# A change to a kernel

A Trainium2 kernel in raw Bass. Each change is traced through the code before it is run; then its result is given, and at the end why.

## The inputs

From the reference program:

~~~python
kernel_name = 'mk_gnn_resnorm_d1_gnn_r8_c74cbb'
_drawn_inputs = setup_inputs
def setup_inputs(seed: int=0):
    np.random.seed(seed)
    _w = jnp.asarray
    def _rec_inputs():
        import jax
        import jax.numpy as jnp
        _gk = jax.random.key(seed)
        x = -0.0003713 + 1 * jax.random.normal(jax.random.fold_in(_gk, 1), (6250, 256), jnp.float32)
        src = jax.random.randint(jax.random.fold_in(_gk, 2), (100000,), 0, 6250, jnp.int32)
        dst = jnp.minimum((6250 * jax.random.uniform(jax.random.fold_in(_gk, 3), (100000,)) ** 2.0).astype(jnp.int32), 49999)
        _o = jnp.argsort(dst, stable=True)
        src = src[_o]
        dst = dst[_o]
        edge_attr_64 = 0.000189758 + 1.00013 * jax.random.normal(jax.random.fold_in(_gk, 12), (100000, 64), jnp.float32)
        return (x, src, dst, edge_attr_64)
    x, src, dst, edge_attr_64 = _rec_inputs()
    def _L0_gnn_setup():
        import jax, jax.numpy as jnp
        import numpy as np
        N_NODES = 6250
        N_EDGES = 100000
        NODE_IN = 256
        EDGE_OUT = 64
        GLOBAL_IN = 128
        NODE_OUT = 256
        HIDDEN = 512
        N_GRAPHS = 64
        key = jax.random.key(seed)
        ks = jax.random.split(key, 8)
        x = jax.random.normal(ks[0], (N_NODES, NODE_IN), dtype=jnp.float32)
        edge_index = jax.random.randint(ks[1], (2, N_EDGES), 0, N_NODES, dtype=jnp.int64)
        edge_attr = jax.random.normal(ks[2], (N_EDGES, EDGE_OUT), dtype=jnp.float32)
        u = jax.random.normal(ks[3], (N_GRAPHS, GLOBAL_IN), dtype=jnp.float32)
        batch = jnp.sort(jax.random.randint(ks[4], (N_NODES,), 0, N_GRAPHS, dtype=jnp.int64))
        in_dim = NODE_IN + EDGE_OUT + GLOBAL_IN
        b1s = 1.0 / np.sqrt(in_dim)
        b2s = 1.0 / np.sqrt(HIDDEN)
        W1 = jax.random.uniform(ks[5], (in_dim, HIDDEN), dtype=jnp.float32, minval=-b1s, maxval=b1s)
        b1 = jnp.zeros((HIDDEN,), dtype=jnp.float32)
        W2 = jax.random.uniform(ks[6], (HIDDEN, NODE_OUT), dtype=jnp.float32, minval=-b2s, maxval=b2s)
        b2 = jnp.zeros((NODE_OUT,), dtype=jnp.float32)
        return {'x': x, 'edge_index': edge_index, 'edge_attr': edge_attr, 'u': u, 'batch': batch, 'W1': W1, 'b1': b1, 'W2': W2, 'b2': b2}
    _L0_gnn_all = _L0_gnn_setup()
    _L0_gnn_in = {k: v for k, v in _L0_gnn_all.items() if k in ('u', 'W1', 'b1', 'W2', 'b2')}
    del _L0_gnn_all
    return {'x': x, 'src': src, 'dst': dst, 'edge_attr_64': edge_attr_64, 'L0_gnn_u': _L0_gnn_in['u'], 'L0_gnn_W1': _L0_gnn_in['W1'], 'L0_gnn_b1': _L0_gnn_in['b1'], 'L0_gnn_W2': _L0_gnn_in['W2'], 'L0_gnn_b2': _L0_gnn_in['b2']}
def setup_inputs(seed=0):
    import zlib
    import numpy as np
    out = dict(_drawn_inputs(seed))
    spreads = {'L0_gnn_b1': (0.0, 0.1), 'L0_gnn_b2': (0.0, 0.1)}
    factors = {}
    for name, (base, spread) in spreads.items():
        noise = np.random.default_rng([zlib.crc32(name.encode()), seed]).standard_normal(out[name].shape)
        drawn = base * np.exp(spread * noise) if base else spread * noise
        out[name] = jnp.asarray(drawn.astype(out[name].dtype))
    for name, factor in factors.items():
        out[name] = (out[name] * factor).astype(out[name].dtype)
    return out
~~~

## The kernel

This version passes the check below. Parts that the changes do not touch are left out, as marked.

~~~python
from contextlib import ExitStack
import concourse.bass as bass
from concourse import mybir
F32 = mybir.dt.float32
F32R = mybir.dt.float32r
BF16 = mybir.dt.bfloat16
I16 = mybir.dt.int16
I32 = mybir.dt.int32
U32 = mybir.dt.uint32
U16 = mybir.dt.uint16
U8 = mybir.dt.uint8
ALU = mybir.AluOpType
ACT = mybir.ActivationFunctionType
AX = mybir.AxisListType
P = 128
NODES, DIM = 6250, 256
EDGES, FEAT = 100000, 64
HID = 512
EPS = 1e-5
NP = 125
COLS = NODES // NP
BUCKETS = COLS // 2
ROW = FEAT + 1
XPART = 112
KX = DIM // P
KH = HID // P
FULL = EDGES // P
PART_ROWS = EDGES - FULL * P
BT = 3
CB = 6
CT = BT * CB
PITCH = [FEAT + 2 * h for h in range(3)]
PLANE_AT = CT * PITCH[1]
EDGE_COLS = 2 * PLANE_AT + CT * PITCH[2]
CHUNKS = -(-(FULL + 1) // CT)
TILES = CHUNKS * CT
BATCHES = CHUNKS * CB
HALF_S = CB // 2
HALF_C = CHUNKS // 2
GROUP = 4
SLOTS = GROUP
assert (BT * P + BUCKETS * (GROUP - 1)) // GROUP <= P
MOST_GROUPS = (BT * P + BUCKETS * (GROUP - 1)) // GROUP
PLANE = FEAT + 2
PART = 3 * PLANE
NODE = PLANE + FEAT
GROW = SLOTS * PART
LAST_EDGES = [sum(P if t < FULL - (CHUNKS - 1) * CT else PART_ROWS if t == FULL - (CHUNKS - 1) * CT else 0
                  for t in range(s, CT, CB)) for s in range(CB)]
MOST_ROWS = (CHUNKS - 1) * CB * MOST_GROUPS + sum((n + BUCKETS * (GROUP - 1)) // GROUP for n in LAST_EDGES)
SUPERS = (MOST_ROWS + BUCKETS * (P - 1)) // P
SUPER_PAIRS = -(-SUPERS // 2)
ZERO_SUPER = 2 * SUPER_PAIRS
TRASH = (ZERO_SUPER + 2) * P
TRASH_SLOTS = CB
ZTRASH = TRASH + TRASH_SLOTS * P
CLEARS = BUCKETS + 1
SORT_ROWS = ZTRASH + CLEARS * P
SPARE = P - MOST_GROUPS
SPARE_FROM = MOST_GROUPS // 32 * 32
SUPER_COLS = -(-SUPERS // P)
PLACES = SLOTS * MOST_GROUPS
PERM = -(-(BT * PLACES + SPARE) // 4) * 4
OWN = 1024
assert MOST_GROUPS * GROUP < OWN
E1 = BUCKETS + 1
SOON = 12
MAGIC = 12582912.0
CLEAR_BATCHES = BATCHES - SOON
CLEAR_LAST = CLEARS * P - (SPARE - 1) * CLEAR_BATCHES
assert 0 < CLEAR_LAST <= CLEAR_BATCHES
FAR = 1.0e6
FAR_ROW = 65000.0
BIN = BUCKETS * CT
TILE_BIN = BUCKETS * CB
BANK_COLS = 512 // ROW
PAIR_BANKS = -(-BUCKETS // BANK_COLS)
BANKS = 2 * PAIR_BANKS
PSUM_BUFS = 3
PAIR_BUFS = 8
HOT_BUFS = 4
BODY = 2 * PAIR_BUFS
UNUSED = 512 - (BUCKETS - (PAIR_BANKS - 1) * BANK_COLS) * ROW
FILLERS = 17
SUP_TURNS = SUPER_PAIRS // PAIR_BUFS
PLACES_AT_ONCE = 4
assert 2 * SUPER_PAIRS - SUP_TURNS * BODY <= PLACES_AT_ONCE
ACT_SLOT = SLOTS - 1
ACT_OF = 4
ACT_TURN = BODY // ACT_OF * (ACT_OF - 1)
def act_slots(k):
    return k // ACT_OF * (ACT_OF - 1) + min(k % ACT_OF, ACT_OF - 1)
TURN = 3
TURNS = CHUNKS // TURN
assert CHUNKS == TURNS * TURN + 2
X_FIRST = 4
X_PAIRS = (COLS - X_FIRST) // 2
X_HALVES = 2 * X_PAIRS
NX = 2 * NP
WHERE_CHUNK = 30
assert CHUNKS % 2 == 0 and X_HALVES == CHUNKS + 2 and X_FIRST % 2 == 0
LOOK = 12
LOOKS = -(-(BATCHES - SOON) // LOOK)
assert LOOKS + 3 <= CHUNKS and LOOK <= SOON
X_COLS = 10
X_PIECES = COLS // X_COLS
X_PIECE = X_COLS * DIM
B2_AHEAD = 3
Z_BUFS = 3
assert X_PIECES * X_COLS == COLS and X_COLS % 2 == 0 and X_COLS // 2 >= B2_AHEAD
STEPS = COLS // 2
PAIR = 10
PAIRS = STEPS // PAIR
NW = 2 * NP
def build(nc, x, src, attr, u, w1, b1, w2, b2, out):
    sorted_rows = nc.dram_tensor("sorted_rows", [SORT_ROWS, GROW], BF16, kind="Internal").ap()
    first_d = nc.dram_tensor("first_d", [BATCHES, E1], U8, kind="Internal").ap()
    jump_d = nc.dram_tensor("jump_d", [BATCHES, E1], U16, kind="Internal").ap()
    clear_d = nc.dram_tensor("clear_d", [CLEARS * P], U32, kind="Internal").ap()
    where_d = nc.dram_tensor("where_d", [2, SUPER_COLS * P], I32, kind="Internal").ap()
    src_main = src[0:FULL * P].rearrange("(p t) -> p t", p=P)
    attr_main = attr[0:FULL * P, :].rearrange("(p t) f -> p (t f)", p=P)
    x_v = x.rearrange("(p c) d -> p (c d)", p=NP)
    out_v = out.rearrange("(p c) d -> p (c d)", p=NP)
    ctx = ExitStack()
    edge_ctx = ExitStack()
    with ctx:
        def sb(name, shape, dt=F32):
            return ctx.enter_context(nc.sbuf_tensor(name, shape, dt))
        def edge_sb(name, shape, dt=F32):
            return edge_ctx.enter_context(nc.sbuf_tensor(name, shape, dt))
        def pb(name, shape, dt=F32):
            return ctx.enter_context(nc.psum_tensor(name, shape, dt))
        def sem(name):
            return ctx.enter_context(nc.semaphore(name))
        where_row = sb("where_row", [1, 2 * SUPER_COLS * P], I32)
        ident = sb("ident", [P, P])
        b2_all = sb("b2_all", [P, DIM])
        eps_col = sb("eps_col", [P, 1])
        node_of = sb("node_of", [P, 2 * P], I16)
        pre = sb("pre", [P, COLS * HID // P * NP])
        stats = sb("stats", [P, 2, 2, 6])
        mv = sb("mv", [P, 2, 2, 2])
        std = sb("std", [P, 2, 2])
        rstd = sb("rstd", [P, 2, 2])
        shift = sb("shift", [P, 2, 2])
        rcount = sb("rcount", [P, COLS])
        zeros = sb("zeros", [P, P], BF16)
        weights_z = sb("weights_z", [P, HID + KH * DIM])
        w1e_raw = weights_z[:, KH * DIM:KH * DIM + HID]
        w2_raw = weights_z[:, 0:KH * DIM]
# ... lines 152 to 202 left out
        def plane(a, h):
            return attr_buf[a][:, h * PLANE_AT:h * PLANE_AT + CT * PITCH[h]].rearrange("p (t f) -> p t f", f=PITCH[h])
        def parts(a, t):
            halves = attr_buf[a][:, :].bitcast(BF16)
            return bass.AP(halves.tensor, 2 * t * FEAT + 1,
                           [list(halves.ap[0]), [2 * (PLANE_AT + 2 * t), 3], [2, PLANE]])
        H_AT = (COLS * KH * NP * 4 - CHUNKS * BIN * 2) // 4
        in_bucket = pre[:, H_AT:COLS * KH * NP].bitcast(BF16)
        def scratch(at, n):
            return perm_all[:, at * TILES:at * TILES + n]
# ... lines 213 to 217 left out
        bucket = payload_all[:, 0:TILES // 2].bitcast(BF16)
        assert 5 * TILES <= CB * PERM // 2 and TILES <= CB * GROW
        EARLY = X_FIRST * KH * NP
        def early(at, n):
            return pre[:, EARLY + at:EARLY + at + n]
# ... lines 223 to 226 left out
        jumps = pre[:, jumps_at:jumps_at + BATCHES * E1 // 2].bitcast(U16)
        assert all((c + X_FIRST + 1) * KH * NP <= jumps_at + (SOON + (c - 1) * LOOK) * E1 // 2 for c in range(1, LOOKS + 1))
        assert (LOOKS + X_FIRST + 1) * KH * NP <= H_AT - BATCHES * E1 // 4
        w1x = early(HID + X_FIRST * DIM, KX * HID)
        xt_first = [early(HID + X_FIRST * DIM + KX * HID + d * KX * NP, KX * NP) for d in range(X_FIRST)]
        made_at = EARLY + HID + X_FIRST * DIM + KX * HID + X_FIRST * KX * NP
        def making(at, n):
            return pre[:, made_at + at:made_at + at + n]
# ... lines 235 to 237 left out
        row_of = making(TILE_BIN + 3 * CB * E1, CB * (1 + E1)).rearrange("p (s b) -> p s b", s=CB)
        assert made_at + TILE_BIN + 3 * CB * E1 + CB * (1 + E1) <= jumps_at
        assert MOST_GROUPS < 256 and SORT_ROWS < FAR_ROW < 65536
        xs = sb("xs", [P, COLS * DIM])
        z = [weights_z[:, b * 2 * DIM:(b + 1) * 2 * DIM] for b in range(Z_BUFS)]
        assert Z_BUFS * 2 * DIM == HID + KH * DIM
        w2r = [sb(f"w2_{part}", [P, KH * DIM], F32R) for part in ("high", "low")]
        w1er = [sb(f"w1e_{part}", [P, HID], F32R) for part in ("high", "low")]
        h_ctx = ExitStack()
        sup_pair = [h_ctx.enter_context(nc.sbuf_tensor(f"sup{k}", [P, 2, SLOTS, PART], BF16)) for k in range(PAIR_BUFS)]
        sup = [sup_pair[k // 2][:, k % 2, :, :] for k in range(BODY)]
        onehot = [h_ctx.enter_context(nc.sbuf_tensor(f"onehot{k}", [P, SLOTS, 2 * P], BF16)) for k in range(HOT_BUFS)]
        apart = [h_ctx.enter_context(nc.sbuf_tensor(f"apart{k}", [P, 2 * P], BF16)) for k in range(2)]
        h_ctx.close()
        means = sb("means", [P, COLS * FEAT])
        mean_parts = [sb(f"mean_parts{b}", [P, 2 * 2, 2, FEAT], F32R) for b in range(2)]
        aggt = [sb(f"aggt{b}", [P, NW], F32R) for b in range(2)]
        h_r = [[sb(f"h{b}_{part}", [P, KH * NW], F32R) for part in ("high", "low")] for b in range(2)]
        place_in = [sup[k][:, :, NODE:NODE + 2].bitcast(F32) for k in range(BODY)]
        ps = pb("ps", [P, 8 * 512])
        def bank(k, n=512, at=0):
            return ps[:, k * 512 + at:k * 512 + at + n]
# ... lines 260 to 290 left out
        s_zrow = sem("s_zrow")
        s_zidx = sem("s_zidx")
        s_supers = sem("s_supers")
        s_lookup = sem("s_lookup")
        s_where = sem("s_where")
        s_where_out = sem("s_where_out")
        s_where_in = sem("s_where_in")
        s_zero_super = sem("s_zero_super")
        s_clear_out = sem("s_clear_out")
        s_clear_in = sem("s_clear_in")
        s_w = sem("s_w")
        s_b1 = sem("s_b1")
        s_b2 = sem("s_b2")
        s_bias_p = sem("s_bias_p")
        s_bias = sem("s_bias")
        s_attr = [sem(f"s_attr{a}") for a in range(TURN)]
        s_rest = sem("s_rest")
        s_low = sem("s_low")
        s_aux = sem("s_aux")
        s_rank_p = sem("s_rank_p")
        s_pos = sem("s_pos")
        s_perm = sem("s_perm")
        s_off = sem("s_off")
        s_last_perm = sem("s_last_perm")
        s_sorted = sem("s_sorted")
# ... lines 316 to 322 left out
        s_xt_lo = sem("s_xt_lo")
        s_left_p = sem("s_left_p")
        s_xt_p = sem("s_xt_p")
        s_xt = sem("s_xt")
        s_pre_p = sem("s_pre_p")
        s_pre = sem("s_pre")
        s_sup = [sem(f"s_sup{k}") for k in range(PAIR_BUFS)]
        s_hot = [sem(f"s_hot{k}") for k in range(HOT_BUFS)]
        s_apart = sem("s_apart")
        s_added = sem("s_added")
        s_table = sem("s_table")
        s_xs = [sem(f"s_xs{k}") for k in range(X_PIECES)]
        s_xb = sem("s_xb")
        s_own_act = sem("s_own_act")
        s_own_dve = sem("s_own_dve")
        s_w2 = sem("s_w2")
        s_rc = sem("s_rc")
        s_agg = sem("s_agg")
        s_aggt_p = sem("s_aggt_p")
        s_aggt = sem("s_aggt")
        s_mean_hi = sem("s_mean_hi")
        s_mean_lo = sem("s_mean_lo")
        s_h_p = sem("s_h_p")
        s_hsum = sem("s_hsum")
        s_h = sem("s_h")
# ... lines 348 to 360 left out
        PSUM_FREE = PSUM_BUFS
        PERM_FREE = CB
        CONSTS = 18 + SLOTS
        SUP_FREE = BODY
        block = ctx.enter_context(nc.Block())
        @block.sync
        def _(sp):
# ... lines 368 to 372 left out
            def load_attr(a, c):
                sp.dma_start(attr_buf[a][:, 0:CT * FEAT], attr_main[:, bass.ds(c * (CT * FEAT), CT * FEAT)]
                             ).then_inc(s_attr[a], 16)
            def load_x(p):
                at = (X_FIRST + 2 * p) * DIM
                for lo, hi in ((0, XPART), (XPART, NP)):
                    sp.dma_start(x_stage[lo:hi, :], x_v[lo:hi, at:at + 2 * DIM]).then_inc(s_x, 16)
            sp.dma_start(w1x.rearrange("p (k n) -> p k n", n=HID), w1[0:DIM, :].rearrange("(k p) n -> p k n", p=P)
                         ).then_inc(s_first_x, 16)
            for lo, hi in ((0, XPART), (XPART, NP)):
                sp.dma_start(x_first[lo:hi, :], x_v[lo:hi, 0:X_FIRST * DIM]).then_inc(s_first_x, 16)
            sp.dma_start(w1u, w1[DIM + FEAT:DIM + FEAT + P, :]).then_inc(s_w, 16)
            with nc.allow_non_contiguous_dma(reason="a vector down the partitions"):
                sp.dma_start(u_col[:, :], u[0, :].rearrange("(p o) -> p o", o=1)).then_inc(s_w, 16)
                sp.dma_start(b1_col[:, :], b1.rearrange("(k p) -> p k", p=P)).then_inc(s_b1, 16)
            for a in range(TURN):
                load_attr(a, a)
            sp.dma_start(b2_all[:, :], b2.partition_broadcast(P)).then_inc(s_b2, 16)
            load_x(0)
            sp.wait_ge(s_clear, 1)
            for k in range(2):
                sp.dma_start(sorted_rows[(ZERO_SUPER + k) * P:(ZERO_SUPER + k + 1) * P, :], zero_rows[:, :]
                             ).then_inc(s_zero_super, 16)
            sp.wait_ge(s_place, 2)
            sp.dma_start(first_d.rearrange("(c s) b -> c (s b)", s=CB),
                         first_u[0:CHUNKS, :, :].rearrange("c s b -> c (s b)")).then_inc(s_place_out, 16)
            sp.wait_ge(s_place, 3)
            sp.dma_start(jump_d.rearrange("(c s) b -> c (s b)", s=CB),
                         jump[0:CHUNKS, :, :].rearrange("c s b -> c (s b)")).then_inc(s_place_out, 16)
            sp.wait_ge(s_place_out, 2 * 16)
            first_row = first_d.rearrange("j b -> (j b)")
            jump_row = jump_d.rearrange("j b -> (j b)")
            for k, (lo, hi) in enumerate(((0, SOON * E1), (SOON * E1, BATCHES * E1))):
                sp.dma_start(first[:, lo:hi], first_row[lo:hi].partition_broadcast(P)).then_inc(s_place_in[k], 16)
                sp.dma_start(jumps[:, lo:hi], jump_row[lo:hi].partition_broadcast(P)).then_inc(s_place_in[k], 16)
            sp.wait_ge(s_zidx, 1)
            sp.dma_start(clear_d.rearrange("(p b) -> p b", p=P), zidx[:, :]).then_inc(s_clear_out, 16)
            sp.wait_ge(s_clear_out, 16)
            whole = (SPARE - 1) * CLEAR_BATCHES
            sp.dma_start(idx[MOST_GROUPS:P - 1, SOON:BATCHES],
                         clear_d[0:whole].rearrange("(p j) -> p j", p=SPARE - 1)).then_inc(s_clear_in, 16)
            sp.dma_start(idx[P - 1:P, SOON:SOON + CLEAR_LAST], clear_d[whole:CLEARS * P].unsqueeze(0)
                         ).then_inc(s_clear_in, 16)
            sp.dma_start(idx[P - 1:P, SOON + CLEAR_LAST:BATCHES], trash_i[P - 1:P, SOON + CLEAR_LAST:BATCHES].bitcast(U32)
                         ).then_inc(s_clear_in, 16)
            def next_pair(p):
                sp.wait_ge(s_xt_p, X_FIRST + p)
                load_x(p)
            def next_chunk(c):
                sp.wait_ge(s_sorted, (c - TURN) * CB + CB + PERM_FREE)
                load_attr(c % TURN, c)
                if c == 3:
                    next_pair(1)
                if c >= 4 and c % 2 == 0:
                    next_pair(c // 2)
            for c in range(TURN, TURNS * TURN):
                next_chunk(c)
                m = c // TURN
                if c % TURN == TURN - 1 and 3 <= m < 5:
                    half = m - 3
                    sp.dma_start(w1e_raw[half * FEAT:(half + 1) * FEAT, :], w1[DIM:DIM + FEAT, :]).then_inc(s_w2, 16)
                if c % TURN == TURN - 1 and 5 <= m < 5 + KH:
                    k = m - 5
                    sp.dma_start(w2_raw[:, k * DIM:(k + 1) * DIM], w2[k * P:(k + 1) * P, :]).then_inc(s_w2, 16)
# ... lines 437 to 448 left out
            sp.wait_ge(s_where_out, 16)
            sp.dma_start(where_row[:, :], where_d.rearrange("w i -> (w i)").unsqueeze(0)).then_inc(s_where_in, 16)
            next_pair(X_PAIRS - 1)
            sp.wait_ge(s_where_in, 16)
            row_regs = [sp.alloc_register(f"row_reg{k}") for k in range(PAIR_BUFS)]
            def find_rows(m, count=PAIR_BUFS):
                sp.load(row_regs[0:count], where_row[0:1, bass.ds(m * PAIR_BUFS + SUPER_COLS * P, count)])
            def super_turn(m, count=PAIR_BUFS, found=False):
                if not found:
                    find_rows(m, count)
                for k in range(count):
                    at = sp.snap(row_regs[k], min_val=0, max_val=ZERO_SUPER * P)
                    sp.wait_ge(s_added, m * BODY + (2 * k + 2))
                    sp.dma_start(sup_pair[k][:, :, :, :].rearrange("p s r w -> p s (r w)"),
                                 sorted_rows[bass.ds(at, 2 * P), :].rearrange("(s p) w -> p s w", p=P)
                                 ).then_inc(s_sup[k], 16)
            find_rows(0)
            sp.wait_ge(s_zero_super, 2 * 16)
            for s in range(CB):
                sp.wait_ge(s_sent[s], 16 * CHUNKS)
            super_turn(0, found=True)
            with sp.Fori(1, SUP_TURNS) as m:
                super_turn(m)
            super_turn(SUP_TURNS, SUPER_PAIRS - SUP_TURNS * PAIR_BUFS)
            sp.wait_ge(s_pre, COLS + 1)
            for k in range(X_PIECES):
                for lo, hi in ((0, XPART), (XPART, NP)):
                    sp.dma_start(xs[lo:hi, k * X_PIECE:(k + 1) * X_PIECE], x_v[lo:hi, k * X_PIECE:(k + 1) * X_PIECE]
                                 ).then_inc(s_xs[k], 16)
            def store_step(g, b):
                sp.wait_ge(s_out, g * 2 + 2)
                for lo, hi in ((0, XPART), (XPART, NP)):
                    sp.dma_start(out_v[lo:hi, bass.ds(g * (2 * DIM), 2 * DIM)],
                                 z[b][lo:hi, :]).then_inc(s_store[b], 16)
            for g in range(STEPS):
                store_step(g, g % Z_BUFS)
            for b in range(Z_BUFS):
                sp.wait_ge(s_store[b], 32 * ((STEPS - b - 1) // Z_BUFS + 2))
        @block.gpsimd
        def _(pool):
            nc.gpsimd.memset(src_i[:, FULL:TILES], 0).then_inc(s_fill, 1)
# ... lines 490 to 564 left out
            for n in range(BATCHES):
# ... lines 566 to 568 left out
                if n == SOON:
                    pool.wait_ge(s_clear_in, 3 * 16)
                    pool.wait_ge(s_idx, 2)
                if n > SOON and (n - SOON) % LOOK == 0:
                    pool.wait_ge(s_idx, 2 + (n - SOON) // LOOK)
                pool.wait_ge(s_pay, n + 1 + PSUM_FREE)
                pool.indirect_dma_start(
                    out=sorted_rows, out_offset=bass.IndirectOffsetOnAxis(ap=idx[:, n:n + 1], axis=0),
                    in_=payload[s][:, :], in_offset=None).then_inc(s_sent[s], 16)
            pool.wait_ge(s_w2, (2 + KH) * 16)
            for high, whole in ((w1er[0], w1e_raw[:, :]), (w2r[0], w2_raw[:, :])):
                nc.gpsimd.tensor_copy(high[:, :], whole).then_inc(s_w_hi, 1)
            nc.gpsimd.memset(w1er[1][:, :].bitcast(F32), 0.0).then_inc(s_w_hi, 1)
            for n, (low, whole, high) in enumerate(((w1er[1][0:FEAT, :], w1e_raw[0:FEAT, :], w1er[0][0:FEAT, :]),
                                                    (w2r[1][:, :], w2_raw[:, :], w2r[0][:, :]))):
                pool.wait_ge(s_w_hi, 3)
                nc.gpsimd.tensor_tensor(low, whole, high.bitcast(F32), ALU.subtract).then_inc(s_w_lo, 1)
            pool.wait_ge(s_b2, 16)
            def add_b2(g):
                if g % (X_COLS // 2) == 0:
                    pool.wait_ge(s_xs[g // (X_COLS // 2)], 2 * 16)
                for c in range(2 * g, 2 * g + 2):
                    column_x = xs[0:NP, c * DIM:(c + 1) * DIM]
                    nc.gpsimd.tensor_tensor(column_x, column_x, b2_all[0:NP, :], ALU.add).then_inc(s_xb, 1)
            for g in range(B2_AHEAD):
                add_b2(g)
            def low_hidden(g, b):
                for c in range(2):
                    at, end = c * KH * NP, (c + 1) * KH * NP
                    pool.wait_ge(s_relu, g * 2 + c + 1)
                    nc.gpsimd.tensor_tensor(h_r[b][1][:, at:end], pre[:, g * KH * NW + at:g * KH * NW + end],
                                            h_r[b][0][:, at:end].bitcast(F32), ALU.subtract).then_inc(s_h_lo, 1)
            pool.sem_inc(s_h_lo, 4)
            for g in range(STEPS):
                low_hidden(g, g % 2)
                if g + B2_AHEAD < STEPS:
                    add_b2(g + B2_AHEAD)
        @block.scalar
        def _(act):
            act.sem_inc(s_pay, PSUM_FREE)
            def node_column(a, c):
                nc.scalar.copy(plane(a, 1)[:, :, FEAT + 1:FEAT + 2], node_at[:, bass.ds(c * CT, CT)].unsqueeze(2)
                               ).then_inc(s_aux, 1)
            def evacuate(c, s, first=False):
                if not first:
                    act.wait_ge(s_sent[s], c * 16)
                act.wait_ge(s_sorted, c * CB + (s + 1 + PERM_FREE))
                nc.scalar.copy(payload[s][0:MOST_GROUPS, :].rearrange("p (r w) -> p r w", w=PART),
                               slots_p[s % PSUM_BUFS][0:MOST_GROUPS]).then_inc(s_pay, 1)
            def find_last_places(c):
                act.wait_ge(s_pos, c + 1)
                act.wait_ge(s_last_perm, c)
                nc.scalar.activation(off_place[:, :], place_of[:, :], ACT.Abs, scale=-1.0,
                                     bias=pos[:, bass.ds(c * CT + (CT - 1), 1)]).then_inc(s_off, 1)
                act.wait_ge(s_off, c + 1)
                act.wait_ge(s_sorted, c * CB + CB)
                nc.scalar.activation(perm[CB - 1][:, (BT - 1) * PLACES:BT * PLACES], off_place[:, :], ACT.Relu, scale=-1.0,
                                     bias=1.0).then_inc(s_last_perm, 1)
            def save_xt(d, b=0):
                act.wait_ge(s_xt_p, d + 1)
                nc.scalar.copy(xt_first[d], xt_p[b]).then_inc(s_xt, 1)
            def save_high(p):
                act.wait_ge(s_xt_p, X_FIRST + p + 1)
                nc.scalar.copy(xt[0][:, :], pair_p).then_inc(s_xt_hi, 1)
            def save_low(p):
                act.wait_ge(s_left_p, p + 1)
                nc.scalar.copy(xt[1][:, :], pair_p).then_inc(s_xt_lo, 1)
            def save_half(h, b=0):
                p, q = h // 2, h % 2
                act.wait_ge(s_pre_p, X_FIRST + h + 2)
                both = pre[:, (X_FIRST + 2 * p) * KH * NP:(X_FIRST + 2 * p + 2) * KH * NP].rearrange(
                    "p (c k n) -> p k c n", c=2, n=NP)
                for k in range(2):
                    last = nc.scalar.activation(both[:, 2 * q + k, :, :],
                                                pre_p[b][:, k * NX:(k + 1) * NX].rearrange("p (c n) -> p c n", n=NP),
                                                ACT.Identity, bias=hid_bias[:, 2 * q + k:2 * q + k + 1])
                last.then_inc(s_pre, 1)
            def save_pre(d, b=0):
                act.wait_ge(s_pre_p, d + 2)
                act.sem_inc(s_own_act, 1)
                for k in range(KH):
                    last = nc.scalar.activation(pre[:, bass.ds(d * (KH * NP) + k * NP, NP)], pre_p[b][:, k * NP:(k + 1) * NP],
                                                ACT.Identity, bias=hid_bias[:, k:k + 1])
                last.then_inc(s_pre, 1)
            def chunk(c, a, first=False, ahead=True):
                for s in range(CB):
# ... lines 655 to 663 left out
                    evacuate(c, s, first)
                    if s == CB - 2 and c == 0:
                        save_low(0)
                    if s == 0:
                        find_last_places(c)
                    if s == 1 and ahead:
                        node_column((a + 1) % TURN, c + 1)
                if c == 0:
# ... lines 672 to 714 left out
            def save_aggt(g, b):
                act.wait_ge(s_aggt_p, g + (1 + PAIR))
                act.wait_ge(s_h_p, g + 1)
                nc.scalar.copy(aggt[b][:, :], aggt_p[b]).then_inc(s_aggt, 1)
            def relu(g, b):
                act.wait_ge(s_hsum, g * 2 + (2 + 4))
                act.wait_ge(s_y, g + 1)
                act.sem_inc(s_own_act, 1)
                nc.scalar.activation(h_r[b][0][:, :], pre[:, bass.ds(g * (KH * NW), KH * NW)], ACT.Relu).then_inc(s_h, 1)
                act.wait_ge(s_h, g + 1)
                act.sem_inc(s_own_act, 1)
                for c in range(2):
                    half = pre[:, bass.ds(g * (KH * NW) + c * (KH * NP), KH * NP)]
                    nc.scalar.activation(half, half, ACT.Relu).then_inc(s_relu, 1)
            def deviation(g, b):
                act.wait_ge(s_mv, g * 2 + 2)
                nc.scalar.activation(std[0:NP, b, :], mv[0:NP, b, :, 1], ACT.Sqrt,
                                     bias=eps_col[0:NP, :]).then_inc(s_std, 1)
            def normalize(g, b):
                act.wait_ge(s_shift, g + 1)
                whole = z[g % Z_BUFS]
                for c in range(2):
                    nc.scalar.activation(whole[0:NP, c * DIM:(c + 1) * DIM], whole[0:NP, c * DIM:(c + 1) * DIM],
                                         ACT.Identity, scale=rstd[0:NP, b, c:c + 1],
                                         bias=shift[0:NP, b, c:c + 1]).then_inc(s_out, 1)
            def step(g, b, left=STEPS):
                deviation(g, b)
                if left > 3:
                    save_aggt(g + 3, 1 - b)
                if left > 2:
                    relu(g + 2, b)
                normalize(g, b)
# ... lines 747 to 750 left out
            relu(1, 1)
            for g in range(STEPS):
                step(g, g % 2, STEPS - g)
        @block.tensor
        def _(pe):
            pe.sem_inc(s_sorted, PERM_FREE)
            pe.sem_inc(s_pre, 1)
            def transpose_x(d, x_rows, b=0):
                for k in range(KX):
                    last = nc.tensor.transpose(xt_p[b][:, k * NP:(k + 1) * NP], x_rows[:, k * P:(k + 1) * P],
                                               ident[0:NP, 0:NP])
                last.then_inc(s_xt_p, 1)
            def first_layer_x(d):
                pe.wait_ge(s_xt, d + 1)
                pe.wait_ge(s_pre, d + 1)
                for k in range(KH):
                    for c in range(KX):
                        last = nc.tensor.matmul(pre_p[0][:, k * NP:(k + 1) * NP],
                                                w1x[:, c * HID + k * P:c * HID + (k + 1) * P],
                                                xt_first[d][:, c * NP:(c + 1) * NP], start=(c == 0), stop=(c == KX - 1))
                last.then_inc(s_pre_p, 1)
            def transpose_pair(p):
                pe.wait_ge(s_x, p * 32 + 32)
                for k in range(KX):
                    for c in range(2):
                        last = nc.tensor.matmul(pair_p[:, (2 * k + c) * NP:(2 * k + c + 1) * NP],
                                                x_stage[0:NP, c * DIM + k * P:c * DIM + (k + 1) * P], ident[0:NP, 0:NP],
                                                is_transpose=True, start=(k == c == 0), stop=(k == c == 1))
                last.then_inc(s_xt_p, 1)
            def subtract_high(p):
                pe.wait_ge(s_xt_hi, p + 1)
                nc.tensor.matmul(pair_p, minus[:, :], xt[0][:, :], start=False, stop=True, skip_group_check=True
                                 ).then_inc(s_left_p, 1)
# ... lines 784 to 796 left out
            def keep_going(n):
                for k in range(n):
                    nc.tensor.matmul(bank(3), ones[:, :], ones[:, 0:1].to_broadcast([P, 512]), start=True, stop=True)
            pe.wait_ge(s_const, 1)
            keep_going(24)
            def transpose_first(d):
                transpose_x(d, x_first[0:NP, d * DIM:(d + 1) * DIM], d // (X_FIRST - 1))
# ... lines 804 to 811 left out
            def count(c):
                return nc.tensor.matmul(count_p[0:CHUNKS, :], one_chunk[:, CHUNKS - 1 - c:2 * CHUNKS - 1 - c],
                                        in_bucket[:, c * BIN:(c + 1) * BIN], start=(c == 0), stop=(c == CHUNKS - 1))
# ... lines 815 to 830 left out
            for k in range(CB - 1):
                last = nc.tensor.matmul(
                    before_p[0:CHUNKS, k + 1:CB, :], ones[0:CHUNKS, 0:CHUNKS],
                    groups_b[0:CHUNKS, k, :].unsqueeze(1).to_broadcast([CHUNKS, CB - 1 - k, BUCKETS]),
                    start=False, stop=(k == CB - 2))
            last.then_inc(s_prefix, 1)
            transpose_first(3)
            def rank(c):
                hots = in_bucket[:, bass.ds(c * BIN, BIN)]
                nc.tensor.matmul(rank_p, tri[:, :], hots, start=True, stop=False)
                for t in range(1, BT):
                    nc.tensor.matmul(rank_p[:, t * TILE_BIN:BIN], ones[:, :], hots[:, 0:(BT - t) * TILE_BIN],
                                     start=False, stop=False)
                begin = first_b[:, :, :].rearrange("c b s -> c (b s)").unsqueeze(1).to_broadcast([P, BT, TILE_BIN])
                nc.tensor.matmul(rank_p.rearrange("p (t n) -> p t n", t=BT),
                                 group_size[:, bass.ds(c, 1)].to_broadcast([P, P]), begin,
                                 start=False, stop=True).then_inc(s_rank_p, 1)
# ... lines 848 to 902 left out
            def clear_table(k):
                nc.tensor.matmul(table_p[k], zeros[:, :], zeros[:, 0:1].to_broadcast([P, table_p[k].shape[1]]),
                                 start=True, stop=False)
# ... lines 906 to 910 left out
            clear_table(0)
            pe.wait_ge(s_pre, COLS)
            clear_table(BANKS - 1)
            pe.wait_ge(s_pre, COLS + 1)
            clear_table(1)
            pe.wait_ge(s_where_in, 16)
            table_regs = [pe.alloc_register(f"table_reg{k}") for k in range(BODY)]
            last_regs = [pe.alloc_register(f"last_reg{k}") for k in range(PLACES_AT_ONCE)]
            def find_tables(regs, at):
                pe.load(regs, where_row[0:1, bass.ds(at, PLACES_AT_ONCE)])
# ... lines 921 to 953 left out
            def transpose_means(g, b):
                if g >= 2:
                    pe.wait_ge(s_aggt, g - 1)
                pe.wait_ge(s_mean_lo, g // 2 + 1)
                for c in range(2):
                    both = mean_parts[g // 2 % 2][0:NP, g % 2 * 2 + c, :, :].rearrange("p s f -> p (s f)")
                    last = nc.tensor.transpose(aggt_p[b][:, c * NP:(c + 1) * NP], both.bitcast(F32), ident[0:NP, 0:NP])
                last.then_inc(s_aggt_p, 1)
            def first_layer_edges(g, b):
                pe.wait_ge(s_aggt, g + 1)
                if g == 1:
                    pe.wait_ge(s_agg, 6)
                pe.wait_ge(s_hsum, g * 2 + 2)
                for k in range(KH):
                    at = k // 2 * 512 + k % 2 * NW
                    nc.tensor.matmul(h_p[b][:, at:at + NW], w1er[0][:, k * P:(k + 1) * P], aggt[b][:, :],
                                     start=True, stop=False)
                    last = nc.tensor.matmul(h_p[b][:, at:at + NW], w1er[1][:, k * P:(k + 1) * P], aggt[b][:, :],
                                            start=False, stop=True)
                last.then_inc(s_h_p, 1)
# ... lines 974 to 1001 left out
        def _(dve):
# ... lines 1003 to 1012 left out
            dve.wait_ge(s_node, 2)
            nc.vector.tensor_scalar(work, src_f, 1.0 / COLS, -0.5 + 0.5 / COLS, ALU.mult, ALU.add).then_inc(s_node, 1)
            dve.wait_ge(s_node, 3)
            nc.vector.tensor_scalar(node_p, work, MAGIC, MAGIC, ALU.add, ALU.subtract).then_inc(s_node, 1)
            dve.wait_ge(s_node, 4)
            nc.vector.scalar_tensor_tensor(node_c, node_p, -float(COLS), src_f, ALU.mult, ALU.add).then_inc(s_node, 1)
            dve.wait_ge(s_node, 5)
            nc.vector.tensor_scalar(work, node_c, 0.5, -0.25, ALU.mult, ALU.add).then_inc(s_node, 1)
# ... lines 1021 to 1037 left out
            def half(a, part, h):
                return plane(a, part)[:, :, 0:FEAT].rearrange("p (t s) f -> p t s f", s=CB)[
                    :, :, h * HALF_S:(h + 1) * HALF_S, :]
            def rest(h, a, loaded):
                dve.wait_ge(s_attr[a], loaded)
                whole, left = half(a, 0, h), half(a, 1, h)
                high = whole.bitcast(BF16).rearrange("p t s (f w) -> p t s f w", w=2)[:, :, :, :, 1]
                nc.vector.tensor_tensor(left, whole, high, ALU.subtract).then_inc(s_rest, 1)
            def low_part(c, h, a):
                dve.wait_ge(s_rest, c * 2 + (h + 1))
                left, low = half(a, 1, h), half(a, 2, h)
                middle = left.bitcast(BF16).rearrange("p t s (f w) -> p t s f w", w=2)[:, :, :, :, 1]
                nc.vector.tensor_tensor(low, left, middle, ALU.subtract).then_inc(s_low, 1)
            def place(c):
                dve.wait_ge(s_rank_p, c + 1)
                nc.vector.tensor_reduce(pos[:, bass.ds(c * CT, CT)].rearrange("p (t s) -> p t s", s=CB), rank_p.rearrange("p (t b s) -> p t s b", b=BUCKETS, s=CB),
                                        AX.X, ALU.min).then_inc(s_pos, 1)
# ... lines 1055 to 1090 left out
            rows = row_of[0:CHUNKS, :, 1:E1]
            nc.vector.scalar_tensor_tensor(rows, super_of[0:CHUNKS, 0:BUCKETS].unsqueeze(1).to_broadcast([CHUNKS, CB, BUCKETS]),
                                           float(P), begin[0:CHUNKS, :, 0:BUCKETS], ALU.mult, ALU.subtract).then_inc(s_supers, 1)
            dve.wait_ge(s_supers, 12)
            nc.vector.tensor_tensor(rows, rows, before_p[0:CHUNKS, :, :], ALU.add).then_inc(s_supers, 1)
            dve.wait_ge(s_supers, 13)
            nc.vector.tensor_tensor(jump[0:CHUNKS, :, :], row_of[0:CHUNKS, :, 1:1 + E1], row_of[0:CHUNKS, :, 0:E1],
                                    ALU.subtract).then_inc(s_place, 1)
            def find_rows(k, lo, hi):
                dve.wait_ge(s_place_in[min(k, 1)], 2 * 16)
                dve.wait_ge(s_pick, 4 + 2 * k)
                n = (hi - lo) * E1
                nc.vector.scalar_tensor_tensor(chosen[:, 0:n], first[:, lo * E1:hi * E1], lane[:, 0:1],
                                               jumps[:, lo * E1:hi * E1], ALU.is_le, ALU.mult).then_inc(s_pick, 1)
                dve.wait_ge(s_pick, 5 + 2 * k)
                nc.vector.tensor_reduce(picked[:, 0:hi - lo], chosen[:, 0:n].rearrange("p (j b) -> p j b", b=E1),
                                        AX.X, ALU.add).then_inc(s_pick, 1)
                dve.wait_ge(s_pick, 6 + 2 * k)
                rows = P if k == 0 else MOST_GROUPS
                nc.vector.scalar_tensor_tensor(idx[0:rows, lo:hi], picked[0:rows, 0:hi - lo], lane[0:rows, 0:1],
                                               trash_i[0:rows, lo:hi], ALU.add, ALU.min).then_inc(s_idx, 1)
            nc.vector.memset(perm_ends, 0.0).then_inc(s_spare_places, 1)
            dve.wait_ge(s_zero_super, 2 * 16)
            place(0)
            def find_places(c, s):
                dve.wait_ge(s_pos, c + 1)
                dve.wait_ge(s_sorted, c * CB + (s + 1))
                for t in range(BT - 1 if s == CB - 1 else BT):
                    last = nc.vector.tensor_scalar(perm[s][:, t * PLACES:(t + 1) * PLACES], place_of[:, :],
                                                   pos[:, bass.ds(c * CT + (t * CB + s), 1)], None, ALU.is_equal)
                last.then_inc(s_perm, 1)
# ... lines 1122 to 1144 left out
            def look(c):
                return c, SOON + (c - 1) * LOOK, min(SOON + c * LOOK, BATCHES)
            def find_supers():
                nc.vector.tensor_tensor(passed[:, :, :],
                                        super_of[:, 1:E1].unsqueeze(1).to_broadcast([P, SUPER_COLS, BUCKETS]),
                                        super_f[:, :].unsqueeze(2).to_broadcast([P, SUPER_COLS, BUCKETS]), ALU.is_le
                                        ).then_inc(s_lookup, 1)
                nc.vector.tensor_scalar(beyond[:, :], super_f[:, :], 2.0, super_of[:, BUCKETS:E1], ALU.mult, ALU.is_ge
# ... lines 1153 to 1177 left out
            def super_turn(m, count=BODY):
                for k in range(count):
                    if k % 2 == 0:
                        dve.wait_ge(s_sup[k // 2], m * 16 + 16)
                    dve.wait_ge(s_added, m * BODY + (k + 1 + SUP_FREE - HOT_BUFS))
                    for r in range(SLOTS if k % ACT_OF == ACT_OF - 1 else ACT_SLOT):
                        last = nc.vector.tensor_scalar(onehot[k % HOT_BUFS][:, r, :], node_of[:, :], place_in[k][:, r, :],
                                                       None, ALU.is_equal)
                    last.then_inc(s_hot[k % HOT_BUFS], 1)
# ... lines 1187 to 1194 left out
            def table_bank(k):
                lo = k // 2 * BANK_COLS
                hi = min(lo + BANK_COLS, BUCKETS)
                return lo, hi, table_p[k].rearrange("p (c r) -> p c r", r=ROW)
            counts = rcount[:, :].rearrange("p (b h) -> p h b", h=2)
            for k in range(BANKS):
                lo, hi, sums = table_bank(k)
                nc.vector.tensor_scalar(counts[:, k % 2, lo:hi].unsqueeze(2), sums[:, :, FEAT:ROW], 1.0, None, ALU.max
                                        ).then_inc(s_rc, 1)
            dve.wait_ge(s_rc, BANKS)
# ... lines 1205 to 1208 left out
            def mean(k):
                lo, hi, sums = table_bank(k)
                nc.vector.tensor_tensor(mean_of[:, k % 2, lo:hi, :], sums[:, :, 0:FEAT],
                                        counts[:, k % 2, lo:hi].unsqueeze(2).to_broadcast([P, hi - lo, FEAT]),
                                        ALU.mult).then_inc(s_agg, 1)
            def hidden_sum(g, b):
                dve.wait_ge(s_h_p, g + 3)
                both = pre[:, bass.ds(g * (2 * KH * NP), 2 * KH * NP)].rearrange("p (c k n) -> p k c n", c=2, n=NP)
                for r in range(2):
                    nc.vector.tensor_tensor(
                        both[:, 2 * r:2 * r + 2, :, :],
                        h_p[b][:, r * 512:r * 512 + 2 * NW].rearrange("p (k c n) -> p k c n", k=2, c=2),
                        both[:, 2 * r:2 * r + 2, :, :], ALU.add).then_inc(s_hsum, 1)
            def split_means(q):
                b, n = q % 2, min(4, COLS - q * 4)
                if q >= 2:
                    dve.wait_ge(s_aggt_p, 2 * q - 2 + PAIR)
                whole = means[0:NP, q * 4 * FEAT:(q * 4 + n) * FEAT].rearrange("p (c f) -> p c f", f=FEAT)
                high, low = mean_parts[b][0:NP, 0:n, 0, :], mean_parts[b][0:NP, 0:n, 1, :]
                nc.vector.tensor_copy(high, whole).then_inc(s_mean_hi, 1)
                dve.wait_ge(s_mean_hi, q + 1)
                nc.vector.tensor_tensor(low, whole, high.bitcast(F32), ALU.subtract).then_inc(s_mean_lo, 1)
            def moments(g, b):
                whole = z[g % Z_BUFS]
                dve.wait_ge(s_xb, g * 2 + 2)
                dve.wait_ge(s_y, g + 3)
                dve.wait_ge(s_store[g % Z_BUFS], g // Z_BUFS * 32 + 32)
                for c in range(2):
                    nc.vector.tensor_tensor(whole[0:NP, c * DIM:(c + 1) * DIM], y_p[b][0:NP, c * DIM:(c + 1) * DIM],
                                            xs[0:NP, bass.ds(g * (2 * DIM) + c * DIM, DIM)],
                                            ALU.add).then_inc(s_z, 1)
                dve.wait_ge(s_z, g * 2 + (2 + 4))
                for c in range(2):
                    nc.vector.bn_stats(stats[0:NP, b, c, :], whole[0:NP, c * DIM:(c + 1) * DIM]).then_inc(s_stats, 1)
                dve.wait_ge(s_stats, g * 2 + 2)
                dve.sem_inc(s_own_dve, 1)
                for c in range(2):
                    nc.vector.bn_aggr(mv[0:NP, b, c, :], stats[0:NP, b, c, :]).then_inc(s_mv, 1)
            def finish_norm(g, b):
                dve.wait_ge(s_std, g + 1)
                nc.vector.reciprocal(rstd[0:NP, b, :], std[0:NP, b, :]).then_inc(s_rstd, 1)
                dve.wait_ge(s_rstd, g + 1)
                nc.vector.scalar_tensor_tensor(shift[0:NP, b, :], mv[0:NP, b, :, 0], -1.0, rstd[0:NP, b, :],
                                               ALU.mult, ALU.mult).then_inc(s_shift, 1)
            def step(g):
                if g % 2 == 0 and 2 * (g // 2 + 2) < STEPS:
                    split_means(g // 2 + 2)
                moments(g, g % 2)
                if g + 2 < STEPS:
                    hidden_sum(g + 2, g % 2)
                finish_norm(g, g % 2)
# ... lines 1260 to 1269 left out
            hidden_sum(1, 1)
            for g in range(STEPS):
                step(g)
_INS = ["x", "src", "edge_attr_64", "L0_gnn_u", "L0_gnn_W1", "L0_gnn_b1", "L0_gnn_W2", "L0_gnn_b2"]
def kernel(**inputs):
# ... lines 1275 to 1280 left out
    for name in _INS:
        a = _np.ascontiguousarray(inputs[name])
        arrays[f"in_{name}"] = a
        args.append(nc.dram_tensor(f"in_{name}", a.shape, _mybir.dt.from_np(a.dtype), kind="ExternalInput").ap())
    out = nc.dram_tensor("out_0", (NODES, DIM), F32, kind="ExternalOutput").ap()
# ... lines 1286 to 1289 left out
~~~

## The check

Each version is built for the chip and then run in the instruction-level simulator with its race detector on. The run must end, and the outputs must be finite and agree with the reference within bounds. A version can fail by a data race, a semaphore race, a deadlock, NaN or inf, wrong values, a read of memory that it has not written, or a refusal by the build. The simulator fills memory that was never written with NaN and refuses most reads of bytes that still belong to an earlier tile. The race detector takes semaphore waits and drains, with what follows from them, as order. Queue order serves between TensorE's matmuls and transposes, except in the row-tile case below; on another engine it does not order a compute instruction's write after an earlier compute instruction's read, whatever the distance. It also counts as data races, when nothing orders them, two engines on one PSUM bank and 32-partition quadrant, reads included; two matmuls from different row tiles of one tiling mode into one bank and quadrant; and two Pool instructions in which different Q7 cores both read or both write the same 16 partitions, the cores being counted from each operand's start partition. A wait on an engine's compute instruction covers its earlier compute instructions. Most reads of SBUF or PSUM bytes last written under another tensor's name are refused, padding included.

## Change 1, to the kernel above

~~~diff
--- before.py
+++ after.py
@@ -105,9 +105,9 @@
 X_COLS = 10
 X_PIECES = COLS // X_COLS
 X_PIECE = X_COLS * DIM
-B2_AHEAD = 3
+X_AHEAD = 2
 Z_BUFS = 3
-assert X_PIECES * X_COLS == COLS and X_COLS % 2 == 0 and X_COLS // 2 >= B2_AHEAD
+assert X_PIECES * X_COLS == COLS and X_COLS % 2 == 0
 STEPS = COLS // 2
 PAIR = 10
 PAIRS = STEPS // PAIR
@@ -135,7 +135,6 @@
             return ctx.enter_context(nc.semaphore(name))
         where_row = sb("where_row", [1, 2 * SUPER_COLS * P], I32)
         ident = sb("ident", [P, P])
-        b2_all = sb("b2_all", [P, DIM])
         eps_col = sb("eps_col", [P, 1])
         node_of = sb("node_of", [P, 2 * P], I16)
         pre = sb("pre", [P, COLS * HID // P * NP])
@@ -300,7 +299,6 @@
         s_clear_in = sem("s_clear_in")
         s_w = sem("s_w")
         s_b1 = sem("s_b1")
-        s_b2 = sem("s_b2")
         s_bias_p = sem("s_bias_p")
         s_bias = sem("s_bias")
         s_attr = [sem(f"s_attr{a}") for a in range(TURN)]
@@ -332,7 +330,7 @@
         s_added = sem("s_added")
         s_table = sem("s_table")
         s_xs = [sem(f"s_xs{k}") for k in range(X_PIECES)]
-        s_xb = sem("s_xb")
+        s_b2x = [sem(f"s_b2x{k}") for k in range(X_PIECES)]
         s_own_act = sem("s_own_act")
         s_own_dve = sem("s_own_dve")
         s_w2 = sem("s_w2")
@@ -387,7 +385,6 @@
                 sp.dma_start(b1_col[:, :], b1.rearrange("(k p) -> p k", p=P)).then_inc(s_b1, 16)
             for a in range(TURN):
                 load_attr(a, a)
-            sp.dma_start(b2_all[:, :], b2.partition_broadcast(P)).then_inc(s_b2, 16)
             load_x(0)
             sp.wait_ge(s_clear, 1)
             for k in range(2):
@@ -473,8 +470,9 @@
             sp.wait_ge(s_pre, COLS + 1)
             for k in range(X_PIECES):
                 for lo, hi in ((0, XPART), (XPART, NP)):
-                    sp.dma_start(xs[lo:hi, k * X_PIECE:(k + 1) * X_PIECE], x_v[lo:hi, k * X_PIECE:(k + 1) * X_PIECE]
-                                 ).then_inc(s_xs[k], 16)
+                    sp.dma_start(xs[lo:hi, k * X_PIECE:(k + 1) * X_PIECE].rearrange("p (c d) -> p c d", d=DIM),
+                                 b2.partition_broadcast(hi - lo).unsqueeze(1).to_broadcast([hi - lo, X_COLS, DIM])
+                                 ).then_inc(s_b2x[k], 16)
             def store_step(g, b):
                 sp.wait_ge(s_out, g * 2 + 2)
                 for lo, hi in ((0, XPART), (XPART, NP)):
@@ -583,15 +581,13 @@
                                                     (w2r[1][:, :], w2_raw[:, :], w2r[0][:, :]))):
                 pool.wait_ge(s_w_hi, 3)
                 nc.gpsimd.tensor_tensor(low, whole, high.bitcast(F32), ALU.subtract).then_inc(s_w_lo, 1)
-            pool.wait_ge(s_b2, 16)
-            def add_b2(g):
-                if g % (X_COLS // 2) == 0:
-                    pool.wait_ge(s_xs[g // (X_COLS // 2)], 2 * 16)
-                for c in range(2 * g, 2 * g + 2):
-                    column_x = xs[0:NP, c * DIM:(c + 1) * DIM]
-                    nc.gpsimd.tensor_tensor(column_x, column_x, b2_all[0:NP, :], ALU.add).then_inc(s_xb, 1)
-            for g in range(B2_AHEAD):
-                add_b2(g)
+            def add_x(k):
+                pool.wait_ge(s_b2x[k], 2 * 16)
+                for lo, hi in ((0, XPART), (XPART, NP)):
+                    pool.dma_start(xs[lo:hi, k * X_PIECE:(k + 1) * X_PIECE], x_v[lo:hi, k * X_PIECE:(k + 1) * X_PIECE],
+                                   accum_op=ALU.add).then_inc(s_xs[k], 16)
+            for k in range(X_AHEAD):
+                add_x(k)
             def low_hidden(g, b):
                 for c in range(2):
                     at, end = c * KH * NP, (c + 1) * KH * NP
@@ -601,8 +597,8 @@
             pool.sem_inc(s_h_lo, 4)
             for g in range(STEPS):
                 low_hidden(g, g % 2)
-                if g + B2_AHEAD < STEPS:
-                    add_b2(g + B2_AHEAD)
+                if g % (X_COLS // 2) == 0 and g // (X_COLS // 2) + X_AHEAD < X_PIECES:
+                    add_x(g // (X_COLS // 2) + X_AHEAD)
         @block.scalar
         def _(act):
             act.sem_inc(s_pay, PSUM_FREE)
@@ -1230,7 +1226,8 @@
                 nc.vector.tensor_tensor(low, whole, high.bitcast(F32), ALU.subtract).then_inc(s_mean_lo, 1)
             def moments(g, b):
                 whole = z[g % Z_BUFS]
-                dve.wait_ge(s_xb, g * 2 + 2)
+                if g % (X_COLS // 2) == 0:
+                    dve.wait_ge(s_xs[g // (X_COLS // 2)], 2 * 16)
                 dve.wait_ge(s_y, g + 3)
                 dve.wait_ge(s_store[g % Z_BUFS], g // Z_BUFS * 32 + 32)
                 for c in range(2):
~~~

### Trace

1. The diff, in order.
   - Constants: `B2_AHEAD = 3` becomes `X_AHEAD = 2`, and one clause of the assert goes.
   - `b2_all` (256 fp32, 1 KiB per partition) goes, and `s_b2` with it.
   - `s_xb` becomes five semaphores `s_b2x[k]`. `s_xs[k]` stays, with a new producer.
   - SP: the early `b2_all` load goes. The ten loads of x into `xs` become ten broadcast loads of b2 into the same ranges, counted by `s_b2x[k]`.
   - Pool: the per-column `add_b2` becomes `add_x(k)`, two accumulating DMAs per piece, counted by `s_xs[k]`. The loop calls it every fifth step.
   - DVE: `moments` waits on `s_xs` at each fifth step instead of on `s_xb`.

2. Shapes of the broadcast load. COLS = 50, X_COLS = 10, X_PIECES = 5, X_PIECE = 2560. The destination `xs[lo:hi, k * X_PIECE:(k + 1) * X_PIECE].rearrange("p (c d) -> p c d", d=DIM)` is [112, 10, 256], then [13, 10, 256]. The source is b2 as [112, 256], unsqueezed to [112, 1, 256] and broadcast to [112, 10, 256]. The shapes agree, and both sides are fp32, so there is no cast on an HWDGE queue.
   Does a repeated element break a rule? The repetition is in the source; the Trainium skill's DMA page allows a source to repeat and restricts only destinations. Each destination element is named once. The last dim is contiguous, 1 KiB runs. With 112 partitions over 16 engines that is about 70 descriptors each, far under 65,535. Legal.

3. Is an accumulating DMA legal where it is issued? `pool.dma_start(..., accum_op=ALU.add)` is on the GpSimd queue. The Trainium skill's DMA page places accumulate on SWDGE only, which this is. Source x_v and destination `xs` are both fp32 [112, 2560] and [13, 2560], so no cast.
   One caution: the same page gives a CCE maximum element count of 2048, while one partition row here is 2560 contiguous elements. It ties this figure to how collectives slice and does not say that a plain accumulating DMA with a longer row is refused or left unsplit. This remains an uncertainty about the builder, not a shown fault.

4. Accumulate against the fill. The page warns that an accumulate reads its destination and writes it later, so the earlier DMA must have landed. `add_x(k)` begins with `pool.wait_ge(s_b2x[k], 2 * 16)`. Exactly two DMAs add 16 each to `s_b2x[k]`, for a total of 32, so the wait passes only when both ranges 0:112 and 112:125 have landed. No third increment shares that semaphore, so a partial count cannot stand in. The two accumulates of one piece touch disjoint partitions, and different pieces have disjoint columns. Each `xs` byte is written once and accumulated once, giving b2 + x, the sum `add_b2` formed.

5. Is every byte that the accumulate reads written under the name `xs`? Five pieces of 2560 cover 12,800 = COLS*DIM columns, and partitions 0:125 are covered by the two ranges. DVE reads `xs[0:NP, ...]` only. The old x loads wrote those same ranges at the same place in SP's program, behind `sp.wait_ge(s_pre, COLS + 1)` and the super loads. The first writer of the reused bytes is still SP at that point, and Pool's accesses follow from SP's completion. No new early access to bytes of the edge phase exists.

6. DVE's reads. At g = 0 `moments` waits for `s_xs[0]` at 32, at g = 5 for `s_xs[1]`, at 10, 15 and 20 for the rest. Step g reads columns 2g and 2g+1. Steps 0..4 read columns 0..9, piece 0; step 12 reads columns 24 and 25, piece 2, waited for at g = 10; step 24 reads 48 and 49, piece 4, waited for at g = 20. Between waits the engine has already passed the right one. `s_xs[k]` receives 16 + 16 and nothing else in the printed lines.

7. Deadlock? Pool issues `add_x(0)` and `add_x(1)` before `pool.sem_inc(s_h_lo, 4)`. Both wait on SP's fills, which need the supers to be placed and `s_pre` to reach 51; `add_b2(0)` depended on SP loads at that same point. SP issues all ten fills before its first `store_step`, so none waits on output.
   In the loop, g = 0 gives `add_x(2)`, g = 5 gives `add_x(3)`, g = 10 gives `add_x(4)`; g = 15 would give 5, which the test `< X_PIECES` stops. `add_x(4)` follows `low_hidden(10)`, which needs relu(10), issued in ACT's step(8); DVE needs piece 4 only at step 20. For piece 2, wanted at g = 10, issue is after `low_hidden(0)`. No cycle.

8. What did the removed `s_xb` wait also order? It made DVE wait for Pool instructions after the weight splits. That matters because `z` lives in `weights_z`: z[0] and z[1] cover columns 0:1024, which are `w2_raw`, and z[2] covers 1024:1536, `w1e_raw`. Pool reads both in the copies and subtracts; DVE overwrites z[0] in moments(0). Is a write after read now open?
   `moments` still has `dve.wait_ge(s_y, g + 3)`. The relu's `s_y >= g + 1` against this g + 3 fits a start value of 2, so DVE waits for y(g). That product has to take the low hidden part, which Pool writes in `low_hidden` with `s_h_lo` after the subtracts, and `w2r[1]`, whose writer signals `s_w_lo`. The body of `second_layer` is left out, so its exact waits are not visible. The low hidden part of each step is new, though, and PE can be ordered after it only by a wait on Pool's completion, which covers Pool's earlier subtracts. PE's completion then carries this to DVE.

9. Other uses of the lost order. Pool's `low_hidden` reads `pre` at group g and writes `h_r[b][1]`. DVE's `hidden_sum(g + 2)` writes another group of `pre`, so it does not collide. The `h_r` reuse is between Pool, ACT and PE, with `s_relu` and `s_y` lines untouched. The former Pool `tensor_tensor` on `xs` is gone, so no pair of Pool compute instructions on it remains.

10. Dropped names. In the printed lines every use of `b2_all`, `s_b2`, `s_xb` and `B2_AHEAD` is removed by the diff. Left-out parts cannot be tested for this. SBUF shrinks by 1 KiB; semaphores grow by three net. `b2_all` stood before the reused regions, and a 1 KiB shift keeps their relative placement.

11. Weighing. The riskiest new access is the accumulating DMA into `xs`, whose ordering is closed by `pool.wait_ge(s_b2x[k], 2 * 16)` before it and `dve.wait_ge(s_xs[g // (X_COLS // 2)], 2 * 16)` after it. The second is the reuse of `weights_z`, carried through `s_y`. What remains is whether the builder takes a 2560-element accumulate row. The forecast is a pass, with a refusal by the build as the main alternative.

Verdict before the run: it passes the check (chance of passing: 77 in 100).

### Result

The version was refused by the build.

~~~text
AssertionError: dma_start(accum_op=add): each DMA descriptor would accumulate 2560 source elements, over the DGE compute engine's limit of 2048 (NEURON_ISA_TPB_DMA_MAX_CCE_ELEMENT); on TRN2 such a descriptor aborts, hangs or returns wrong sums. Pass max_dma_last_dim=8192 (bytes) or smaller to split the rows.
  line 1283, in kernel: build(nc, *args, out)
  line 485, in build: @block.gpsimd
  line 590, in _: add_x(k)
  line 587, in add_x: pool.dma_start(xs[lo:hi, k * X_PIECE:(k + 1) * X_PIECE], x_v[lo:hi, k * X_PIECE:(k + 1) * X_PIECE],
~~~

## Trying a fix

Step 3 raised this limit as a caution: `X_PIECE` is 2560 elements, and the message sets 2048 per accumulating descriptor. The change's `accum_op=ALU.add` line sets it off, for both ranges. Each row must be split; 5120 bytes gives two descriptors of 1280 and keeps pieces and counts unchanged.

~~~diff
--- before.py
+++ after.py
@@ -586,5 +586,5 @@
                 for lo, hi in ((0, XPART), (XPART, NP)):
                     pool.dma_start(xs[lo:hi, k * X_PIECE:(k + 1) * X_PIECE], x_v[lo:hi, k * X_PIECE:(k + 1) * X_PIECE],
-                                   accum_op=ALU.add).then_inc(s_xs[k], 16)
+                                   accum_op=ALU.add, max_dma_last_dim=X_PIECE // 2 * 4).then_inc(s_xs[k], 16)
             for k in range(X_AHEAD):
                 add_x(k)
~~~

The message names `max_dma_last_dim` and allows 8192 bytes or smaller; 5120 divides the 10240-byte row evenly. Each call stays one DMA, so `s_xs[k]` still reaches 32, and the halves touch disjoint bytes. Descriptors double, with 224 runs for 112 partitions. The remaining risk is in blocks built after Pool's: a left-out use of a removed name, or the order before `z` overwrites `weights_z`. A pass is the likelier result. Chance of passing: 82 in 100.

The patched version passed the check.

The pass confirms that rows split at 5120 bytes are accepted and give right sums, in the simulator and not on a chip. The patch cures the fault and keeps the whole change: still one DMA for each range, with the waits and the count of 32 untouched. It gives up only the single descriptor per row. No other printed DMA has `accum_op`. The pass also shows that the blocks built after Pool's hid no second fault that the check reports.

## Why change 1 failed

The rule that decides the case is the builder's bound on the elements that one accumulating descriptor may carry; the Trainium skill's DMA page gives the same figure as the CCE maximum on trn2. It does not bind a plain copy. That protected these lines before the change: SP loaded `xs` by plain copies, and `add_b2` added columns of 256 elements with a Pool `tensor_tensor`, which uses no descriptor.

On a chip. The build refuses this version, so no program exists and nothing reaches a chip.

The trace in hindsight. Step 3 went wrong. It set the row length beside the limit, then wrote "This remains an uncertainty about the builder, not a shown fault", and step 11 carried that into a forecast of a pass. The page states the maximum as a property of CCE, the unit that adds in the data stream, and the AllReduce slicing as its consequence. The printed call has no splitting argument, and both sides are contiguous over `X_COLS * DIM` elements, so nothing shown shortened the run. The ratio 2560 to 2048 was enough to forecast a refusal.

Step 10 counted the semaphores rightly: `s_b2` and `s_xb` go and five `s_b2x` come, a net of three. The patched version keeps the layout after the 1 KiB removal and passed. Step 8 inferred the `s_y` chain through unprinted waits; the patched version keeps that arrangement too.

To carry over. When a DMA gains `accum_op`, multiply out the contiguous run that one descriptor will carry and compare it with the 2048-element limit; a row length that suited a plain copy may be too long, and the row must then be split.
